# A change to a kernel

A Trainium2 kernel in raw Bass. Each change is traced through the code before it is run; then its result is given, and at the end why.

## The inputs

From the reference program:

~~~python
kernel_name = 'mk_audio_tower_d1_tok_audfeat768_r4_ad7947'
~~~

The reference program's inputs, by name, type and shape:

~~~text
x: float32 [32, 375, 192]
L0_tok_gamma: float32 [192]
L0_tok_beta: float32 [192]
L0_tok_w: float32 [192]
L0_tok_b: float32 [1]
L0_attn_w_qkv: float32 [192, 576]
L0_attn_b_qkv: float32 [576]
L0_attn_w_l: float32 [12, 12]
L0_attn_b_l: float32 [12]
L0_attn_w_w: float32 [12, 12]
L0_attn_b_w: float32 [12]
L0_attn_w_proj: float32 [192, 192]
L0_attn_b_proj: float32 [192]
L0_ffn_router_w: float32 [8, 192]
L0_ffn_Wg: float32 [8, 768, 192]
L0_ffn_Wu: float32 [8, 768, 192]
L0_ffn_Wd: float32 [8, 192, 768]
~~~

## The kernel

This version passes the check below. Parts that the changes do not touch are left out, as marked.

~~~python
import concourse.bass as bass
from concourse import mybir
from contextlib import ExitStack
F32 = mybir.dt.float32
F32R = mybir.dt.float32r
U32 = mybir.dt.uint32
I32 = mybir.dt.int32
ALU = mybir.AluOpType
ACT = mybir.ActivationFunctionType
AX = mybir.AxisListType
B, N, C = 32, 375, 192
KEEP = int(N * 0.7)
H, D = 12, 16
E, F = 8, 768
EPS = 1e-5
SCALE = D ** -0.5
TPP = 3
NP = N // TPP
XW = C + 2
GROUPS = 4
BG = B // GROUPS
TILE = 88
SIZES = [TILE, TILE, KEEP - 2 * TILE]
CH = C // 2
ROWS = H * KEEP
RT = -(-ROWS // 128)
P_RING = 4
CA = 128
CB = C - CA
LAG_T, LAG_LO, LAG_AV, LAG_ACC = 2, 3, 4, 5
def rows_of(r):
    return min(128, ROWS - 128 * r)
def last_tile(h):
    return (KEEP * (h + 1) - 1) // 128
def last_head(r):
    return (128 * r + rows_of(r) - 1) // KEEP
def before(r, ring):
    if r >= ring:
        return r - ring + 1
    return max(q for q in range(RT) if q % ring == r % ring) + 1 - RT
HEAD_PARTS = [(h, 0, h * D) for h in range(CA // D)] + \
    [(h, 1, h * D - CA + twice) for h in range(CA // D, H) for twice in (0, CB)]
W_LOADS = 8 + H + 2 * len(HEAD_PARTS)
BL_PARTS = [(g, r, max(g * KEEP - 128 * r, 0), min((g + 1) * KEEP - 128 * r, 128))
            for g in range(H) for r in range(g * KEEP // 128, last_tile(g) + 1)]
T = B * KEEP
REGION = -(-T // 128) * 128
TILES = (2 * T + E * 127) // 128
TILES += TILES % 2
SLOTS = -(-(E * REGION + (TILES + 2) * 128) // 128 ** 2) * 128 ** 2
HF = F // 2
COLS = B * 3
def build(nc, x, gamma, beta, tok_w, tok_b, w_qkv, b_qkv, w_l, b_l, w_w, b_w, w_proj, b_proj,
          router_wT, WgT, WuT, WdT, out, xs, who, n_rows):
    outer = ExitStack()
    with outer:
        outer.enter_context(nc.allow_non_contiguous_dma(reason="biases and slot numbers"))
        def sem(name):
            return outer.enter_context(nc.semaphore(name))
        def alloc(ctx, name, shape, dt=F32):
            return ctx.enter_context(nc.sbuf_tensor(name, shape, dt))
        def sb(name, shape, dt=F32):
            return alloc(outer, name, shape, dt)
        bank = [outer.enter_context(nc.psum_tensor(f"bank{i}", [128, 512], F32)) for i in range(8)]
        ident = sb("ident", [128, 128])
# ... lines 66 to 70 left out
        tile_e = sb("tile_e", [1, TILES + 2], I32)
        tile_at = sb("tile_at", [1, TILES + 2], I32)
        att = ExitStack()
        wq = alloc(att, "wq", [CH, 2, 3 * C])
        bqk = alloc(att, "bqk", [CH, 4])
        bv = alloc(att, "bv", [TILE, C])
        wl = alloc(att, "wl", [CH, 2, H])
        bl = alloc(att, "bl", [128, RT])
        ww = alloc(att, "ww", [128, 2, H])
        bw = alloc(att, "bw", [128, 2])
# ... lines 81 to 103 left out
        earlier = alloc(sel, "earlier", [NP, TPP, N])
# ... lines 105 to 110 left out
        place = alloc(sel, "place", [NP, 2, TPP], U32)
        sel.close()
        x_in = alloc(att, "x_in", [TILE, 3, XW])
        hn = alloc(att, "hn", [TILE, 3, C])
        hnT = alloc(att, "hnT", [CH, 2, KEEP])
        qs = alloc(att, "qs", [CH, 2, KEEP])
        kT = alloc(att, "kT", [CH, 2 * 2 * KEEP])
        v = alloc(att, "v", [TILE, 3, C])
        vb = alloc(att, "vb", [128, 2])
        qh = alloc(att, "qh", [CH, 2, ROWS])
        vs = alloc(att, "vs", [TILE, 3, 2 * CA + 4 * CB], F32R)
        nmax = alloc(att, "nmax", [128, RT])
        nbias = alloc(att, "nbias", [128, RT])
        zsum = alloc(att, "zsum", [128, RT])
        rz = alloc(att, "rz", [128, RT])
        prob = alloc(att, "prob", [128, P_RING, 3 * TILE])
# ... lines 127 to 177 left out
        dve_passed, pool_passed = sem("dve_passed"), sem("pool_passed")
# ... lines 179 to 189 left out
        w_loaded, ww_loaded = sem("w_loaded"), sem("ww_loaded")
# ... lines 191 to 193 left out
        x_res_loaded, x_res_ready = sem("x_res_loaded"), sem("x_res_ready")
        hn_ready, hnT_psum, hnT_ready = sem("hn_ready"), sem("hnT_psum"), sem("hnT_ready")
        q_psum, qs_ready, k_psum, kT_ready = sem("q_psum"), sem("qs_ready"), sem("k_psum"), sem("kT_ready")
        v_psum, v_ready, vb_psum, vb_ready = sem("v_psum"), sem("v_ready"), sem("vb_psum"), sem("vb_ready")
        vhi_ready, vlo_ready = sem("vhi_ready"), sem("vlo_ready")
        qh_ready = sem("qh_ready")
        s_psum, max_done, bias_ready = sem("s_psum"), sem("max_done"), sem("bias_ready")
        exp_done, rz_done, prob_ready = sem("exp_done"), sem("rz_done"), sem("prob_ready")
        t_psum, p_hi_ready, p_lo_ready = sem("t_psum"), sem("p_hi_ready"), sem("p_lo_ready")
        u_psum, acc_done = sem("u_psum"), sem("acc_done")
        proj_psum, hres_ready, n2_ready = sem("proj_psum"), sem("hres_ready"), sem("n2_ready")
        ve_ready, pow_ready = sem("ve_ready"), sem("pow_ready")
# ... lines 206 to 208 left out
        slots_ready, ids_sent = sem("slots_ready"), sem("ids_sent")
# ... lines 210 to 226 left out
            def __init__(self, eng, signal, per):
                self.eng, self.sem, self.per, self.n, self.base = eng, signal, per, 0, 0
            def start(self, n):
                self.base, self.n = n * self.per, 0
            def mark(self, ins):
                self.n += 1
                ins.then_inc(self.sem, 1)
            def sync(self, apart=None):
                if apart is not None:
                    wait_apart(self.eng, self.sem, self.base + self.n, apart)
                else:
                    self.eng.wait_ge(self.sem, self.base + self.n)
            def link(self, ins):
                self.mark(ins)
                self.sync()
            def end(self):
                assert self.n == self.per, (self.n, self.per)
        def wait_apart(eng, signal, value, passed):
            eng.wait_ge(signal, value)
            eng.sem_inc(passed, 1)
        def wait(eng, signal, value):
            if not isinstance(value, int) or value > 0:
                eng.wait_ge(signal, value)
        def batches(eng, body):
            body(0, False, True, True)
            with eng.Fori(1, B - 1) as b:
                body(b, True, True, True)
            body(B - 1, True, True, False)
            body(B, True, False, False)
        def tok_rows(b, t):
            return bass.ds(b * KEEP + TILE * t, SIZES[t])
        PROJ, N2T, ROUTE, POS = 7, 14, 16, 19
        HN, HNT, QQ, KK, VV, VB = 0, 2, 4, 5, 9, 11
        def lagging(b, r, lag, prev, this):
            if r >= lag:
                return [(b, r - lag)] if this else []
            return [(b - 1, r - lag + RT)] if prev else []
        def lagging_heads(b, r, lag, prev, this):
            return [(bb, h, j) for j in range(2) for bb, q in lagging(b, r, lag + j, prev, this)
                    for h in range(H) if last_tile(h) == q]
        @block.sync
        def _(sp):
# ... lines 269 to 272 left out
                for b in range(g * BG, g * BG + BG):
                    sp.dma_start(xe4[:, b, :, 0:C], xv[:, b]).then_inc(x_loaded[g], 16)
            half_rows = w_proj[CA:C, :]
            for dst, src in ((wq[:], w_qkv.rearrange("(j p) n -> p j n", p=CH)),
                             (wp[:, 0, :], w_proj[0:CA, :]), (wp[0:CB, 1, :], half_rows), (wp[CB:CA, 1, :], half_rows),
                             (rw[:], router_wT.rearrange("(j p) n -> p j n", p=CH)),
                             (bqk[:], b_qkv[0:2 * C].rearrange("(j p) -> p j", p=CH)),
                             (bv[:], b_qkv[2 * C:3 * C].partition_broadcast(TILE)),
                             (bp[:], b_proj.partition_broadcast(TILE))):
                sp.dma_start(dst, src).then_inc(w_loaded, 16)
            for hd in range(H):
                p, j = hd * D % CH, hd * D // CH
                sp.dma_start(wl[p:p + D, j, :], w_l[hd].partition_broadcast(D)).then_inc(w_loaded, 16)
            for hd, j, p in HEAD_PARTS:
                sp.dma_start(ww[p:p + D, j, :], w_w[:, hd].partition_broadcast(D)).then_inc(w_loaded, 16)
                sp.dma_start(bw[p:p + D, j:j + 1], b_w[hd:hd + 1].partition_broadcast(D)).then_inc(w_loaded, 16)
            for g, r, lo, hi in BL_PARTS:
                sp.dma_start(bl[lo:hi, r:r + 1], b_l[g:g + 1].partition_broadcast(hi - lo)).then_inc(bl_loaded, 16)
# ... lines 291 to 310 left out
            def body(b, prev, this, nxt):
                if nxt:
                    sp.wait_ge(x_in_used, b + 1)
                    load_x(b + 1)
                if prev:
                    store(b - 1)
                if this:
                    load_res(b)
# ... lines 319 to 339 left out
        def _(pool):
# ... lines 341 to 389 left out
            def v_lo(b):
                pool.wait_ge(vhi_ready, b + 1)
                pool.tensor_tensor(vs[:, :, CA:2 * CA], v[:, :, 0:CA], vs[:, :, 0:CA].bitcast(F32), ALU.subtract)
                pool.tensor_tensor(vs[:, :, 2 * CA + CB:2 * CA + 2 * CB], v[:, :, CA:C],
                                   vs[:, :, 2 * CA:2 * CA + CB].bitcast(F32), ALU.subtract).then_inc(vlo_ready, 1)
            def residual(b):
                pool.wait_ge(x_res_loaded, 32 * b + 32)
                for t in range(3):
                    n = SIZES[t]
                    ins = pool.tensor_tensor(x_res[0:n, t, :], x_res[0:n, t, :], bp[0:n, :], ALU.add)
                ins.then_inc(x_res_ready, 1)
            def inv_std(b):
                pool.wait_ge(ve_ready, b + 1)
                pool.tensor_tensor(ra[:], ve[:], half[:], ALU.pow).then_inc(pow_ready, 1)
            def send_ids(b):
                wait_apart(pool, slots_ready, b + 1, pool_passed)
                for t in range(3):
                    n = SIZES[t]
                    for k in range(2):
                        pool.indirect_dma_start(out=who, out_offset=bass.IndirectOffsetOnAxis(ap=slot_u[0:n, k, t:t + 1], axis=0),
                                                in_=who_out[0:n, k, t, :], in_offset=None).then_inc(ids_sent, 16)
            def body(b, prev, this, nxt):
                if this:
                    v_lo(b)
                if prev:
                    inv_std(b - 1)
                if this:
                    residual(b)
                if prev:
                    send_ids(b - 1)
                    pool.wait_ge(ids_sent, 16 * 6 * b)
                    pool.sem_inc(ids_free, 1)
            pool.wait_ge(ids_zeroed, 48)
            pool.sem_inc(ids_free, 1)
            batches(pool, body)
            pool.wait_ge(ids_sent, 16 * 6 * B)
            pool.sem_inc(att_over, 1)
            pool.wait_ge(att_over, 4)
# ... lines 428 to 468 left out
        def _(act):
# ... lines 470 to 483 left out
            with act.Fori(1, B // 2) as i:
                spread(i)
            act.wait_ge(prep_ready, 1)
            def hnT_out(b):
                act.wait_ge(hnT_psum, b + 1)
                for j in range(2):
                    ins = nc.scalar.activation(hnT[:, j, :], bank[6 + j][0:CH, 0:KEEP], ACT.Copy)
                ins.then_inc(hnT_ready, 1)
            def n2T_out(b):
                act.wait_ge(n2T_psum, b + 1)
                for j in range(2):
                    ins = nc.scalar.activation(n2T[:, j, :], bank[6 + j][0:CH, 0:KEEP], ACT.Copy)
                ins.then_inc(n2T_ready, 1)
            def q_head(b, g):
                for j in range(2):
                    ins = nc.scalar.activation(qh[:, j, g * KEEP:(g + 1) * KEEP], qs[:, j, :], ACT.Copy,
                                               scale=wl[:, j, g:g + 1])
                ins.then_inc(qh_ready, 1)
            def exp_out(b, r):
                n = rows_of(r)
                act.wait_ge(bias_ready, b * RT + r + 1)
                wait(act, t_psum, b * RT + before(r, P_RING))
                nc.scalar.activation(prob[0:n, r % P_RING, 0:KEEP], bank[r % 2][0:n, 0:KEEP], ACT.Exp,
                                     bias=nbias[0:n, r:r + 1], accum_out=zsum[0:n, r:r + 1]).then_inc(exp_done, 1)
            def p_hi_out(b, r):
                n = rows_of(r)
                act.wait_ge(t_psum, b * RT + r + 1)
                nc.scalar.activation(p_hi[:, :, 128 * r:128 * r + n],
                                     bank[2 + r % 2][0:TILE, 0:384].rearrange("p (t q) -> p t q", t=3)[:, :, 0:n],
                                     ACT.Copy).then_inc(p_hi_ready, 1)
# ... lines 514 to 519 left out
            def soft2(b):
                act.wait_ge(dl_ready, b + 1)
                nc.scalar.activation(ed[:], dl[:], ACT.Exp).then_inc(ed_ready, 1)
            def body(b, prev, this, nxt):
                for r in range(RT):
                    if this:
                        exp_out(b, r)
                    for bb, q in lagging(b, r, LAG_T, prev, this):
                        p_hi_out(bb, q)
                    if this and r == LAG_ACC:
                        v_hi(b)
                    if nxt and r == HNT:
                        hnT_out(b + 1)
                    if prev and r == N2T:
                        n2T_out(b - 1)
                    if prev and r == ROUTE + 1:
                        soft2(b - 1)
                    heads = [g for g in range(H) if nxt and max(last_tile(g), QQ + 1) + 1 == r]
                    for g in heads:
                        if g == 0:
                            act.wait_ge(qs_ready, b + 2)
                        act.wait_ge(s_psum, b * RT + last_tile(g) + 1)
                        q_head(b + 1, g)
                    if this and r == 0 and prev:
                        act.wait_ge(s_psum, b * RT)
                        q_head(b, H - 1)
            hnT_out(0)
            act.wait_ge(qs_ready, 1)
            for g in range(H):
                q_head(0, g)
            batches(act, body)
            act.wait_ge(n2T_ready, B)
            act.sem_inc(att_over, 1)
            act.wait_ge(att_over, 4)
            def gate(i, k):
                act.wait_ge(gu_psum, 2 * i + k + 1)
# ... lines 556 to 576 left out
        def _(pe):
# ... lines 578 to 587 left out
            def hnT_in(b):
                pe.wait_ge(hn_ready, b + 1)
                wait(pe, pos_used, b - 1)
                for j in range(2):
                    for t in range(3):
                        n = SIZES[t]
                        ins = pe.transpose(bank[6 + j][0:CH, TILE * t:TILE * t + n], hn[0:n, t, j * CH:(j + 1) * CH], ident[0:n, 0:n])
                ins.then_inc(hnT_psum, 1)
            def qk_in(b, which, signal):
                for c in range(2):
                    for k in range(2):
                        ins = pe.matmul(bank[6 + c][0:CH, 0:KEEP], wq[:, k, which * C + c * CH:which * C + (c + 1) * CH], hnT[:, k, :],
                                        start=(k == 0), stop=(k == 1))
                ins.then_inc(signal, 1)
            def v_in(b):
                for t in range(3):
                    n = SIZES[t]
                    dst = bank[6 + t // 2][0:n, (t % 2) * C:(t % 2) * C + C]
                    for k in range(2):
                        ins = pe.matmul(dst, hnT[:, k, TILE * t:TILE * t + n], wq[:, k, 2 * C:3 * C], start=(k == 0), stop=(k == 1))
                ins.then_inc(v_psum, 1)
            def vb_in(b):
                pe.wait_ge(v_ready, b + 1)
                for j, (c, m) in enumerate(((0, CA), (CA, CB))):
                    for t in range(3):
                        ins = pe.matmul(bank[6][0:m, j:j + 1], v[:, t, c:c + m], ones[0:TILE, 0:1], start=(t == 0), stop=(t == 2))
                ins.then_inc(vb_psum, 1)
            def scores(b, r):
                n = rows_of(r)
                if r == 0:
                    pe.wait_ge(kT_ready, b + 1)
                pe.wait_ge(qh_ready, b * H + last_head(r) + 1)
                wait(pe, exp_done, b * RT + before(r, 2))
                for k in range(2):
                    ins = pe.matmul(bank[r % 2][0:n, 0:KEEP], qh[:, k, 128 * r:128 * r + n],
                                    kT[:, bass.ds((b & 1) * 2 * KEEP + k * KEEP, KEEP)], start=(k == 0), stop=(k == 1))
                ins.then_inc(s_psum, 1)
            def turn(b, r):
                n = rows_of(r)
                pe.wait_ge(prob_ready, b * RT + r + 1)
                wait(pe, p_lo_ready, b * RT + before(r, 2))
                for t in range(3):
                    ins = pe.transpose(bank[2 + r % 2][0:TILE, 128 * t:128 * t + n], prob[0:n, r % P_RING, TILE * t:TILE * t + TILE], ident[0:n, 0:n])
                ins.then_inc(t_psum, 1)
# ... lines 632 to 670 left out
            def body(b, prev, this, nxt):
                for r in range(RT):
                    if this:
                        scores(b, r)
                    for bb, q in lagging(b, r, LAG_T, prev, this):
                        turn(bb, q)
                    for bb, h, j in lagging_heads(b, r, LAG_AV, prev, this):
                        av(bb, h, j)
                    if nxt and r == HNT:
                        hnT_in(b + 1)
                    if nxt and r == QQ:
                        pe.wait_ge(hnT_ready, b + 2)
                        qk_in(b + 1, 0, q_psum)
                    if nxt and r == KK:
                        pe.wait_ge(qs_ready, b + 2)
                        qk_in(b + 1, 1, k_psum)
                    if prev and r == PROJ:
                        if nxt:
                            pe.wait_ge(kT_ready, b + 2)
                        proj(b - 1)
                    if nxt and r == VV:
                        if prev:
                            pe.wait_ge(hres_ready, b)
                        else:
                            pe.wait_ge(kT_ready, b + 2)
                        v_in(b + 1)
                    if nxt and r == VB:
                        vb_in(b + 1)
                    if prev and r == N2T:
                        if nxt:
                            pe.wait_ge(vb_ready, b + 2)
                        n2T_in(b - 1)
                    if prev and r == ROUTE:
                        route_in(b - 1)
                    if prev and r == POS:
                        pos_in(b - 1)
            pe.wait_ge(prep_ready, 1)
            pe.wait_ge(w_loaded, 16 * W_LOADS)
            hnT_in(0)
            pe.wait_ge(hnT_ready, 1)
            qk_in(0, 0, q_psum)
            pe.wait_ge(qs_ready, 1)
            qk_in(0, 1, k_psum)
            pe.wait_ge(kT_ready, 1)
# ... lines 715 to 750 left out
            def expert(i):
                return pe.value_load(tile_e[0:1, bass.ds(i, 1)], min_val=0, max_val=E - 1)
# ... lines 753 to 771 left out
        def _(dve):
# ... lines 773 to 834 left out
            dve.wait_ge(prep_ready, 1)
            dve.wait_ge(w_loaded, 16 * W_LOADS)
            def hn_make(b):
                dve.wait_ge(x_in_loaded, 32 * b + 32)
                wait(dve, hnT_psum, b)
                for t in range(3):
                    n = SIZES[t]
                    ins = dve.tensor_scalar(hn[0:n, t, :], x_in[0:n, t, 0:C], x_in[0:n, t, C:C + 1], x_in[0:n, t, C + 1:C + 2],
                                            ALU.subtract, ALU.mult)
                ins.then_inc(hn_ready, 1)
                dve.wait_ge(hn_ready, b + 1)
                dve.sem_inc(x_in_used, 1)
            def q_out(b):
                dve.wait_ge(q_psum, b + 1)
                wait(dve, qh_ready, b * H)
                for c in range(2):
                    ins = dve.tensor_scalar(qs[:, c, :], bank[6 + c][0:CH, 0:KEEP], bqk[:, c:c + 1], SCALE, ALU.add, ALU.mult)
                ins.then_inc(qs_ready, 1)
            def k_out(b):
                dve.wait_ge(k_psum, b + 1)
                for c in range(2):
                    ins = dve.tensor_scalar(kT[:, bass.ds((b & 1) * 2 * KEEP + c * KEEP, KEEP)], bank[6 + c][0:CH, 0:KEEP], bqk[:, 2 + c:3 + c], None, ALU.add)
                ins.then_inc(kT_ready, 1)
            def v_out(b):
                dve.wait_ge(v_psum, b + 1)
                wait(dve, vlo_ready, b)
                for t in range(3):
                    n = SIZES[t]
                    ins = dve.tensor_tensor(v[0:n, t, :], bank[6 + t // 2][0:n, (t % 2) * C:(t % 2) * C + C], bv[0:n, :], ALU.add)
                ins.then_inc(v_ready, 1)
            def vb_out(b):
                dve.wait_ge(vb_psum, b + 1)
                wait(dve, acc_done, 2 * ((b - 1) * H + 1))
                dve.tensor_tensor(vb[:, 0:1], bank[6][:, 0:1], bw[:, 0:1], ALU.mult)
                dve.tensor_tensor(vb[0:CB, 1:2], bank[6][0:CB, 1:2], bw[0:CB, 1:2], ALU.mult).then_inc(vb_ready, 1)
# ... lines 870 to 873 left out
            def row_bias(b, r):
                n = rows_of(r)
                dve.wait_ge(max_done, b * RT + r + 1)
                dve.tensor_scalar(nbias[0:n, r:r + 1], nmax[0:n, r:r + 1], bl[0:n, r:r + 1], bl[0:n, r:r + 1],
                                  ALU.subtract, ALU.add).then_inc(bias_ready, 1)
            def row_recip(b, r):
                n = rows_of(r)
                dve.wait_ge(exp_done, b * RT + r + 1)
                dve.reciprocal(rz[0:n, r:r + 1], zsum[0:n, r:r + 1]).then_inc(rz_done, 1)
            def row_scale(b, r):
                n = rows_of(r)
                dve.wait_ge(rz_done, b * RT + r + 1)
                dve.tensor_scalar(prob[0:n, r % P_RING, 0:KEEP], prob[0:n, r % P_RING, 0:KEEP], rz[0:n, r:r + 1], None, ALU.mult).then_inc(prob_ready, 1)
            def p_lo_out(b, r):
                n = rows_of(r)
                at = slice(128 * r, 128 * r + n)
                dve.wait_ge(p_hi_ready, b * RT + r + 1)
                dve.tensor_tensor(p_lo[:, :, at], bank[2 + r % 2][0:TILE, 0:384].rearrange("p (t q) -> p t q", t=3)[:, :, 0:n],
                                  p_hi[:, :, at].bitcast(F32), ALU.subtract).then_inc(p_lo_ready, 1)
            def accumulate(b, h, j):
                if h == 0 and j == 0:
                    wait(dve, proj_psum, b)
                    dve.wait_ge(vb_ready, b + 1)
                dve.wait_ge(u_psum, 2 * (b * H + h) + j + 1)
                if h == 0:
                    ins = dve.tensor_scalar(oT[:, j, :], bank[4 + j][:, 0:KEEP], ww[:, j, h:h + 1], vb[:, j:j + 1], ALU.mult, ALU.add)
                else:
                    dve.wait_ge(acc_done, 2 * (b * H + h) + j - 1)
                    ins = dve.scalar_tensor_tensor(out=oT[:, j, :], in0=bank[4 + j][:, 0:KEEP], scalar=ww[:, j, h:h + 1],
                                                   in1=oT[:, j, :], op0=ALU.mult, op1=ALU.add)
                ins.then_inc(acc_done, 1)
# ... lines 905 to 926 left out
            def n2_out(b):
                c = post_c
                dve.wait_ge(pow_ready, b + 1)
                c.link(dve.tensor_tensor(rb[:], ra[:], ra[:], ALU.mult))
                c.link(dve.tensor_tensor(rb[:], rb[:], ve[:], ALU.mult))
                c.link(dve.tensor_scalar(rb[:], rb[:], -0.5, 0.5, ALU.mult, ALU.add))
                c.link(dve.tensor_tensor(rb[:], rb[:], ra[:], ALU.mult))
                c.link(dve.tensor_tensor(rb[:], rb[:], ra[:], ALU.add))
                dve.wait_ge(n_stored, 32 * b + 32)
                for t in range(2):
                    c.mark(dve.tensor_scalar(n2[:, t, :], hres[:, t, :], mv2[:, t, 0:1], rb[:, t:t + 1], ALU.subtract, ALU.mult))
                dve.tensor_scalar(n2[:, 2, :], hres[:, 2, :], mv2[:, 2, 0:1], rb[:, 2:3], ALU.subtract, ALU.mult).then_inc(n2_ready, 1)
                c.end()
            def route_out(b):
# ... lines 941 to 945 left out
                c.sync(dve_passed)
                for t in range(3):
                    c.mark(dve.max(mx[:, t, :], lg[:, t, :]))
                c.sync(dve_passed)
                for t in range(3):
                    c.mark(dve.max_index(ix[:, t, :], mx[:, t, :], lg[:, t, :]))
                c.link(dve.tensor_tensor(dl[:], mx[:, :, 1], mx[:, :, 0], ALU.subtract))
                dve.sem_inc(dl_ready, 1)
                c.link(dve.tensor_copy(ixf[:], ix[:, :, 0:2]))
                for k in range(2):
                    c.mark(dve.tensor_tensor(oh[:, k], iota8[:], ixf[:, :, k:k + 1].to_broadcast([TILE, 3, E]), ALU.is_equal))
                c.sync()
                c.link(dve.tensor_tensor(ohs[:], oh[:, 0], oh[:, 1], ALU.add))
                c.link(dve.tensor_tensor(ohs[:], ohs[:], valid[:], ALU.mult))
                dve.sem_inc(oh_ready, 1)
# ... lines 961 to 982 left out
            def body(b, prev, this, nxt):
                for r in range(RT):
                    if this:
                        row_max(b, r)
                    for bb, q in lagging(b, r, 1, prev, this):
                        row_recip(bb, q)
                    if this:
                        row_bias(b, r)
                    for bb, q in lagging(b, r, 1, prev, this):
                        row_scale(bb, q)
                    for bb, q in lagging(b, r, LAG_LO, prev, this):
                        p_lo_out(bb, q)
                    for bb, h, j in lagging_heads(b, r, LAG_ACC, prev, this):
                        accumulate(bb, h, j)
                    if nxt and r == HN:
                        hn_make(b + 1)
                    if nxt and r == QQ + 1:
                        q_out(b + 1)
                    if nxt and r == KK + 1:
                        k_out(b + 1)
                    if prev and r == PROJ + 1:
                        hres_out(b - 1)
                    if prev and r == PROJ + 3:
                        n2_out(b - 1)
                    if nxt and r == VV + 1:
                        v_out(b + 1)
                    if nxt and r == VB + 1:
                        vb_out(b + 1)
                    if prev and r == ROUTE + 1:
                        route_out(b - 1)
                    if prev and r == POS + 1:
                        slot_out(b - 1)
            dve.wait_ge(bl_loaded, 16 * len(BL_PARTS))
            hn_make(0)
            q_out(0)
            k_out(0)
            v_out(0)
            vb_out(0)
            batches(dve, body)
# ... lines 1022 to 1026 left out
            L = tb_c.link
# ... lines 1028 to 1076 left out
def kernel(x, L0_tok_gamma, L0_tok_beta, L0_tok_w, L0_tok_b, L0_attn_w_qkv, L0_attn_b_qkv, L0_attn_w_l,
# ... lines 1078 to 1082 left out
    def up(w):
        return np.ascontiguousarray(np.transpose(np.asarray(w).reshape(E * F, 2, CH), (2, 1, 0)))
# ... lines 1085 to 1094 left out
    ins = [nc.dram_tensor(name, a.shape, mybir.dt.from_np(a.dtype), kind="ExternalInput").ap() for name, a in arrays.items()]
    out = nc.dram_tensor("out", (T + 128, C), F32, kind="ExternalOutput").ap()
    xs = nc.dram_tensor("xs", (B * N, XW), F32, kind="Internal").ap()
    who = nc.dram_tensor("who", (SLOTS, 2), U32, kind="Internal").ap()
    n_rows = nc.dram_tensor("n_rows", (T + 128, C), F32, kind="Internal").ap()
# ... lines 1100 to 1103 left out
~~~

## The check

Each version is built for the chip and then run in the instruction-level simulator with its race detector on. The run must end, and the outputs must be finite and agree with the reference within bounds. A version can fail by a data race, a semaphore race, a deadlock, NaN or inf, wrong values, a read of memory that it has not written, or a refusal by the build. The simulator fills memory that was never written with NaN and refuses most reads of bytes that still belong to an earlier tile. The race detector takes semaphore waits and drains, with what follows from them, as order. Queue order serves between TensorE's matmuls and transposes, except in the row-tile case below; on another engine it does not order a compute instruction's write after an earlier compute instruction's read, whatever the distance. It also counts as data races, when nothing orders them, two engines on one PSUM bank and 32-partition quadrant, reads included; two matmuls from different row tiles of one tiling mode into one bank and quadrant; and two Pool instructions in which different Q7 cores both read or both write the same 16 partitions, the cores being counted from each operand's start partition. A wait on an engine's compute instruction covers its earlier compute instructions. Most reads of SBUF or PSUM bytes last written under another tensor's name are refused, padding included.

## Change 1, to the kernel above

~~~diff
--- before.py
+++ after.py
@@ -24,9 +24,10 @@
 CH = C // 2
 ROWS = H * KEEP
 RT = -(-ROWS // 128)
-P_RING = 4
+P_RING = 5
 CA = 128
 CB = C - CA
+DUP = CA + 2 * CB
 LAG_T, LAG_LO, LAG_AV, LAG_ACC = 2, 3, 4, 5
 def rows_of(r):
     return min(128, ROWS - 128 * r)
@@ -40,7 +41,7 @@
     return max(q for q in range(RT) if q % ring == r % ring) + 1 - RT
 HEAD_PARTS = [(h, 0, h * D) for h in range(CA // D)] + \
     [(h, 1, h * D - CA + twice) for h in range(CA // D, H) for twice in (0, CB)]
-W_LOADS = 8 + H + 2 * len(HEAD_PARTS)
+W_LOADS = 9 + 8 + 3 * len(HEAD_PARTS)
 BL_PARTS = [(g, r, max(g * KEEP - 128 * r, 0), min((g + 1) * KEEP - 128 * r, 128))
             for g in range(H) for r in range(g * KEEP // 128, last_tile(g) + 1)]
 T = B * KEEP
@@ -71,10 +72,11 @@
         tile_e = sb("tile_e", [1, TILES + 2], I32)
         tile_at = sb("tile_at", [1, TILES + 2], I32)
         att = ExitStack()
-        wq = alloc(att, "wq", [CH, 2, 3 * C])
-        bqk = alloc(att, "bqk", [CH, 4])
+        w_raw = alloc(att, "w_raw", [128, 2, 3 * C])
+        wq = alloc(att, "wq", [128, 4, 2 * DUP + C], F32R)
+        bqk = alloc(att, "bqk", [128, 4])
         bv = alloc(att, "bv", [TILE, C])
-        wl = alloc(att, "wl", [CH, 2, H])
+        wl = alloc(att, "wl", [128, 2, H])
         bl = alloc(att, "bl", [128, RT])
         ww = alloc(att, "ww", [128, 2, H])
         bw = alloc(att, "bw", [128, 2])
@@ -111,14 +113,15 @@
         place = alloc(sel, "place", [NP, 2, TPP], U32)
         sel.close()
         x_in = alloc(att, "x_in", [TILE, 3, XW])
-        hn = alloc(att, "hn", [TILE, 3, C])
-        hnT = alloc(att, "hnT", [CH, 2, KEEP])
-        qs = alloc(att, "qs", [CH, 2, KEEP])
-        kT = alloc(att, "kT", [CH, 2 * 2 * KEEP])
+        hn = alloc(att, "hn", [TILE, 3, DUP])
+        hnT = alloc(att, "hnT", [128, 3, KEEP], F32R)
+        qs = alloc(att, "qs", [128, 2, KEEP])
+        kT = alloc(att, "kT", [128, 2 * 4 * KEEP], F32R)
         v = alloc(att, "v", [TILE, 3, C])
         vb = alloc(att, "vb", [128, 2])
-        qh = alloc(att, "qh", [CH, 2, ROWS])
+        qh = alloc(att, "qh", [128, 3, ROWS], F32R)
         vs = alloc(att, "vs", [TILE, 3, 2 * CA + 4 * CB], F32R)
+        q_full = alloc(att, "q_full", [128, 2, KEEP])
         nmax = alloc(att, "nmax", [128, RT])
         nbias = alloc(att, "nbias", [128, RT])
         zsum = alloc(att, "zsum", [128, RT])
@@ -196,9 +199,11 @@
         q_psum, qs_ready, k_psum, kT_ready = sem("q_psum"), sem("qs_ready"), sem("k_psum"), sem("kT_ready")
         v_psum, v_ready, vb_psum, vb_ready = sem("v_psum"), sem("v_ready"), sem("vb_psum"), sem("vb_ready")
         vhi_ready, vlo_ready = sem("vhi_ready"), sem("vlo_ready")
-        qh_ready = sem("qh_ready")
+        qh_hi, qh_lo_a, qh_lo_b = sem("qh_hi"), sem("qh_lo_a"), sem("qh_lo_b")
+        bq_ready, q_full_ready = sem("bq_ready"), sem("q_full_ready")
+        w_hi_ready, w_lo_ready, hnT_hi, kT_hi = sem("w_hi_ready"), sem("w_lo_ready"), sem("hnT_hi"), sem("kT_hi")
         s_psum, max_done, bias_ready = sem("s_psum"), sem("max_done"), sem("bias_ready")
-        exp_done, rz_done, prob_ready = sem("exp_done"), sem("rz_done"), sem("prob_ready")
+        exp_done, rz_ready, prob_ready = sem("exp_done"), sem("rz_ready"), sem("prob_ready")
         t_psum, p_hi_ready, p_lo_ready = sem("t_psum"), sem("p_hi_ready"), sem("p_lo_ready")
         u_psum, acc_done = sem("u_psum"), sem("acc_done")
         proj_psum, hres_ready, n2_ready = sem("proj_psum"), sem("hres_ready"), sem("n2_ready")
@@ -253,14 +258,24 @@
                 body(b, True, True, True)
             body(B - 1, True, True, False)
             body(B, True, False, False)
+        def w_blocks(j):
+            pairs = []
+            for i in range(2):
+                pairs.append((lambda w, c=i * DUP: w[:, c:c + CA], w_raw[:, j, i * C:i * C + CA]))
+                pairs.append((lambda w, c=i * DUP + CA: w[:, c:c + 2 * CB].rearrange("p (a q) -> p a q", a=2),
+                              w_raw[:, j, i * C + CA:i * C + C].unsqueeze(1).to_broadcast([128, 2, CB])))
+            pairs.append((lambda w: w[:, 2 * DUP:2 * DUP + C], w_raw[:, j, 2 * C:3 * C]))
+            return pairs
         def tok_rows(b, t):
             return bass.ds(b * KEEP + TILE * t, SIZES[t])
-        PROJ, N2T, ROUTE, POS = 7, 14, 16, 19
-        HN, HNT, QQ, KK, VV, VB = 0, 2, 4, 5, 9, 11
+        PROJ, N2T, ROUTE, POS = 7, 14, 16, 20
+        HN, HNT, QQ, KK, VV, VB = 0, 1, 3, 5, 9, 11
         def lagging(b, r, lag, prev, this):
             if r >= lag:
                 return [(b, r - lag)] if this else []
             return [(b - 1, r - lag + RT)] if prev else []
+        def head_slot(g):
+            return max(last_tile(g), QQ + 1) + 1
         def lagging_heads(b, r, lag, prev, this):
             return [(bb, h, j) for j in range(2) for bb, q in lagging(b, r, lag + j, prev, this)
                     for h in range(H) if last_tile(h) == q]
@@ -273,17 +288,19 @@
                 for b in range(g * BG, g * BG + BG):
                     sp.dma_start(xe4[:, b, :, 0:C], xv[:, b]).then_inc(x_loaded[g], 16)
             half_rows = w_proj[CA:C, :]
-            for dst, src in ((wq[:], w_qkv.rearrange("(j p) n -> p j n", p=CH)),
+            for dst, src in ((w_raw[:, 0, :], w_qkv[0:CA, :]), (w_raw[0:CB, 1, :], w_qkv[CA:C, :]),
+                             (w_raw[CB:CA, 1, :], w_qkv[CA:C, :]),
                              (wp[:, 0, :], w_proj[0:CA, :]), (wp[0:CB, 1, :], half_rows), (wp[CB:CA, 1, :], half_rows),
                              (rw[:], router_wT.rearrange("(j p) n -> p j n", p=CH)),
-                             (bqk[:], b_qkv[0:2 * C].rearrange("(j p) -> p j", p=CH)),
                              (bv[:], b_qkv[2 * C:3 * C].partition_broadcast(TILE)),
                              (bp[:], b_proj.partition_broadcast(TILE))):
                 sp.dma_start(dst, src).then_inc(w_loaded, 16)
-            for hd in range(H):
-                p, j = hd * D % CH, hd * D // CH
+            for i in range(2):
+                for p, j, c in ((0, 0, 0), (CB, 0, CB), (0, 1, CA), (CB, 1, CA)):
+                    sp.dma_start(bqk[p:p + CB, 2 * i + j:2 * i + j + 1],
+                                 b_qkv[i * C + c:i * C + c + CB].rearrange("(p o) -> p o", o=1)).then_inc(w_loaded, 16)
+            for hd, j, p in HEAD_PARTS:
                 sp.dma_start(wl[p:p + D, j, :], w_l[hd].partition_broadcast(D)).then_inc(w_loaded, 16)
-            for hd, j, p in HEAD_PARTS:
                 sp.dma_start(ww[p:p + D, j, :], w_w[:, hd].partition_broadcast(D)).then_inc(w_loaded, 16)
                 sp.dma_start(bw[p:p + D, j:j + 1], b_w[hd:hd + 1].partition_broadcast(D)).then_inc(w_loaded, 16)
             for g, r, lo, hi in BL_PARTS:
@@ -392,15 +409,25 @@
                 pool.tensor_tensor(vs[:, :, CA:2 * CA], v[:, :, 0:CA], vs[:, :, 0:CA].bitcast(F32), ALU.subtract)
                 pool.tensor_tensor(vs[:, :, 2 * CA + CB:2 * CA + 2 * CB], v[:, :, CA:C],
                                    vs[:, :, 2 * CA:2 * CA + CB].bitcast(F32), ALU.subtract).then_inc(vlo_ready, 1)
+                pool.wait_ge(vlo_ready, b + 1)
+            def q_lo(b, g):
+                wait_apart(pool, qh_hi, b * H + g + 1, pool_passed)
+                at = slice(g * KEEP, (g + 1) * KEEP)
+                pool.tensor_scalar(q_full[CB:CA, g % 2, :], qs[CB:CA, 1, :], wl[CB:CA, 1, g:g + 1], None, ALU.mult).then_inc(q_full_ready, 1)
+                pool.wait_ge(q_full_ready, b * H + g + 1)
+                pool.tensor_tensor(qh[CB:CA, 2, at], q_full[CB:CA, g % 2, :], qh[CB:CA, 2, at].bitcast(F32), ALU.subtract).then_inc(qh_lo_b, 1)
+                pool.wait_ge(qh_lo_b, b * H + g + 1)
             def residual(b):
                 pool.wait_ge(x_res_loaded, 32 * b + 32)
                 for t in range(3):
                     n = SIZES[t]
                     ins = pool.tensor_tensor(x_res[0:n, t, :], x_res[0:n, t, :], bp[0:n, :], ALU.add)
                 ins.then_inc(x_res_ready, 1)
+                pool.wait_ge(x_res_ready, b + 1)
             def inv_std(b):
                 pool.wait_ge(ve_ready, b + 1)
                 pool.tensor_tensor(ra[:], ve[:], half[:], ALU.pow).then_inc(pow_ready, 1)
+                pool.wait_ge(pow_ready, b + 1)
             def send_ids(b):
                 wait_apart(pool, slots_ready, b + 1, pool_passed)
                 for t in range(3):
@@ -409,18 +436,31 @@
                         pool.indirect_dma_start(out=who, out_offset=bass.IndirectOffsetOnAxis(ap=slot_u[0:n, k, t:t + 1], axis=0),
                                                 in_=who_out[0:n, k, t, :], in_offset=None).then_inc(ids_sent, 16)
             def body(b, prev, this, nxt):
+                def next_q_lo(heads):
+                    if nxt:
+                        for g in heads:
+                            q_lo(b + 1, g)
+                if this and prev:
+                    q_lo(b, H - 1)
                 if this:
                     v_lo(b)
+                next_q_lo(range(3))
                 if prev:
                     inv_std(b - 1)
+                next_q_lo(range(3, 7))
                 if this:
                     residual(b)
+                next_q_lo(range(7, 10))
                 if prev:
                     send_ids(b - 1)
+                next_q_lo(range(10, 11))
+                if prev:
                     pool.wait_ge(ids_sent, 16 * 6 * b)
                     pool.sem_inc(ids_free, 1)
             pool.wait_ge(ids_zeroed, 48)
             pool.sem_inc(ids_free, 1)
+            for g in range(H):
+                q_lo(0, g)
             batches(pool, body)
             pool.wait_ge(ids_sent, 16 * 6 * B)
             pool.sem_inc(att_over, 1)
@@ -487,8 +527,26 @@
             def hnT_out(b):
                 act.wait_ge(hnT_psum, b + 1)
                 for j in range(2):
-                    ins = nc.scalar.activation(hnT[:, j, :], bank[6 + j][0:CH, 0:KEEP], ACT.Copy)
-                ins.then_inc(hnT_ready, 1)
+                    ins = nc.scalar.activation(hnT[:, 2 * j, :], bank[6 + j][:, 0:KEEP], ACT.Copy)
+                ins.then_inc(hnT_hi, 1)
+            def q_out(b):
+                act.wait_ge(q_psum, b + 1)
+                wait(act, qh_lo_a, b * H)
+                wait(act, qh_lo_b, b * H)
+                for j in range(2):
+                    ins = nc.scalar.activation(qs[:, j, :], bank[6 + j][:, 0:KEEP], ACT.Identity, bias=bqk[:, j:j + 1], scale=SCALE)
+                ins.then_inc(qs_ready, 1)
+            def k_out(b):
+                act.wait_ge(k_psum, b + 1)
+                for j in range(2):
+                    ins = nc.scalar.activation(kT[:, bass.ds((b & 1) * 4 * KEEP + 2 * j * KEEP, KEEP)], bank[6 + j][:, 0:KEEP],
+                                               ACT.Identity, bias=bqk[:, 2 + j:3 + j])
+                ins.then_inc(kT_hi, 1)
+            def row_scale(b, r):
+                n = rows_of(r)
+                act.wait_ge(rz_ready, b * RT + r + 1)
+                nc.scalar.activation(prob[0:n, r % P_RING, 0:KEEP], prob[0:n, r % P_RING, 0:KEEP], ACT.Copy,
+                                     scale=rz[0:n, r:r + 1]).then_inc(prob_ready, 1)
             def n2T_out(b):
                 act.wait_ge(n2T_psum, b + 1)
                 for j in range(2):
@@ -496,9 +554,9 @@
                 ins.then_inc(n2T_ready, 1)
             def q_head(b, g):
                 for j in range(2):
-                    ins = nc.scalar.activation(qh[:, j, g * KEEP:(g + 1) * KEEP], qs[:, j, :], ACT.Copy,
+                    ins = nc.scalar.activation(qh[:, 2 * j, g * KEEP:(g + 1) * KEEP], qs[:, j, :], ACT.Copy,
                                                scale=wl[:, j, g:g + 1])
-                ins.then_inc(qh_ready, 1)
+                ins.then_inc(qh_hi, 1)
             def exp_out(b, r):
                 n = rows_of(r)
                 act.wait_ge(bias_ready, b * RT + r + 1)
@@ -524,6 +582,8 @@
                 for r in range(RT):
                     if this:
                         exp_out(b, r)
+                    for bb, q in lagging(b, r, 1, prev, this):
+                        row_scale(bb, q)
                     for bb, q in lagging(b, r, LAG_T, prev, this):
                         p_hi_out(bb, q)
                     if this and r == LAG_ACC:
@@ -532,10 +592,13 @@
                         hnT_out(b + 1)
                     if prev and r == N2T:
                         n2T_out(b - 1)
-                    if prev and r == ROUTE + 1:
+                    if prev and r == ROUTE + 2:
                         soft2(b - 1)
-                    heads = [g for g in range(H) if nxt and max(last_tile(g), QQ + 1) + 1 == r]
-                    for g in heads:
+                    if nxt and r == QQ + 1:
+                        q_out(b + 1)
+                    if nxt and r == KK + 1:
+                        k_out(b + 1)
+                    for g in [g for g in range(H) if nxt and head_slot(g) == r]:
                         if g == 0:
                             act.wait_ge(qs_ready, b + 2)
                         act.wait_ge(s_psum, b * RT + last_tile(g) + 1)
@@ -543,7 +606,15 @@
                     if this and r == 0 and prev:
                         act.wait_ge(s_psum, b * RT)
                         q_head(b, H - 1)
+            act.wait_ge(w_loaded, 16 * W_LOADS)
+            act.wait_ge(bq_ready, 1)
+            for j in range(2):
+                for dst, src in w_blocks(j):
+                    ins = nc.scalar.activation(dst(wq[:, 2 * j]), src, ACT.Copy)
+            ins.then_inc(w_hi_ready, 1)
             hnT_out(0)
+            q_out(0)
+            k_out(0)
             act.wait_ge(qs_ready, 1)
             for g in range(H):
                 q_head(0, g)
@@ -591,20 +662,23 @@
                 for j in range(2):
                     for t in range(3):
                         n = SIZES[t]
-                        ins = pe.transpose(bank[6 + j][0:CH, TILE * t:TILE * t + n], hn[0:n, t, j * CH:(j + 1) * CH], ident[0:n, 0:n])
+                        ins = pe.transpose(bank[6 + j][:, TILE * t:TILE * t + n], hn[0:n, t, j * CA:(j + 1) * CA], ident[0:n, 0:n])
                 ins.then_inc(hnT_psum, 1)
+            HN_PRODUCTS = ((CA, 0, 0), (CA, 0, 1), (CA, 1, 0), (CA, 2, 2), (CB, 3, 2))
             def qk_in(b, which, signal):
                 for c in range(2):
-                    for k in range(2):
-                        ins = pe.matmul(bank[6 + c][0:CH, 0:KEEP], wq[:, k, which * C + c * CH:which * C + (c + 1) * CH], hnT[:, k, :],
-                                        start=(k == 0), stop=(k == 1))
+                    at = which * DUP + c * CA
+                    for n, (rows, w, x) in enumerate(HN_PRODUCTS):
+                        ins = pe.matmul(bank[6 + c][:, 0:KEEP], wq[0:rows, w, at:at + CA], hnT[0:rows, x, :],
+                                        start=(n == 0), stop=(n == len(HN_PRODUCTS) - 1))
                 ins.then_inc(signal, 1)
             def v_in(b):
                 for t in range(3):
                     n = SIZES[t]
                     dst = bank[6 + t // 2][0:n, (t % 2) * C:(t % 2) * C + C]
-                    for k in range(2):
-                        ins = pe.matmul(dst, hnT[:, k, TILE * t:TILE * t + n], wq[:, k, 2 * C:3 * C], start=(k == 0), stop=(k == 1))
+                    for i, (rows, w, x) in enumerate(HN_PRODUCTS):
+                        ins = pe.matmul(dst, hnT[0:rows, x, TILE * t:TILE * t + n], wq[0:rows, w, 2 * DUP:2 * DUP + C],
+                                        start=(i == 0), stop=(i == len(HN_PRODUCTS) - 1))
                 ins.then_inc(v_psum, 1)
             def vb_in(b):
                 pe.wait_ge(v_ready, b + 1)
@@ -616,11 +690,13 @@
                 n = rows_of(r)
                 if r == 0:
                     pe.wait_ge(kT_ready, b + 1)
-                pe.wait_ge(qh_ready, b * H + last_head(r) + 1)
+                pe.wait_ge(qh_lo_a, b * H + last_head(r) + 1)
+                pe.wait_ge(qh_lo_b, b * H + last_head(r) + 1)
                 wait(pe, exp_done, b * RT + before(r, 2))
-                for k in range(2):
-                    ins = pe.matmul(bank[r % 2][0:n, 0:KEEP], qh[:, k, 128 * r:128 * r + n],
-                                    kT[:, bass.ds((b & 1) * 2 * KEEP + k * KEEP, KEEP)], start=(k == 0), stop=(k == 1))
+                products = ((CA, 0, 0), (CA, 1, 0), (CA, 0, 1), (CA, 2, 2), (CB, 2, 3))
+                for i, (rows, q, k) in enumerate(products):
+                    ins = pe.matmul(bank[r % 2][0:n, 0:KEEP], qh[0:rows, q, 128 * r:128 * r + n],
+                                    kT[0:rows, bass.ds((b & 1) * 4 * KEEP + k * KEEP, KEEP)], start=(i == 0), stop=(i == len(products) - 1))
                 ins.then_inc(s_psum, 1)
             def turn(b, r):
                 n = rows_of(r)
@@ -707,6 +783,7 @@
             pe.wait_ge(prep_ready, 1)
             pe.wait_ge(w_loaded, 16 * W_LOADS)
             hnT_in(0)
+            pe.wait_ge(w_lo_ready, 1)
             pe.wait_ge(hnT_ready, 1)
             qk_in(0, 0, q_psum)
             pe.wait_ge(qs_ready, 1)
@@ -839,21 +916,29 @@
                 wait(dve, hnT_psum, b)
                 for t in range(3):
                     n = SIZES[t]
-                    ins = dve.tensor_scalar(hn[0:n, t, :], x_in[0:n, t, 0:C], x_in[0:n, t, C:C + 1], x_in[0:n, t, C + 1:C + 2],
-                                            ALU.subtract, ALU.mult)
+                    mean, rstd = x_in[0:n, t, C:C + 1], x_in[0:n, t, C + 1:C + 2]
+                    dve.tensor_scalar(hn[0:n, t, 0:CA], x_in[0:n, t, 0:CA], mean, rstd, ALU.subtract, ALU.mult)
+                    ins = dve.tensor_scalar(hn[0:n, t, CA:DUP].rearrange("p (a q) -> p a q", a=2),
+                                            x_in[0:n, t, CA:C].unsqueeze(1).to_broadcast([n, 2, CB]), mean, rstd, ALU.subtract, ALU.mult)
                 ins.then_inc(hn_ready, 1)
                 dve.wait_ge(hn_ready, b + 1)
                 dve.sem_inc(x_in_used, 1)
-            def q_out(b):
-                dve.wait_ge(q_psum, b + 1)
-                wait(dve, qh_ready, b * H)
-                for c in range(2):
-                    ins = dve.tensor_scalar(qs[:, c, :], bank[6 + c][0:CH, 0:KEEP], bqk[:, c:c + 1], SCALE, ALU.add, ALU.mult)
-                ins.then_inc(qs_ready, 1)
-            def k_out(b):
-                dve.wait_ge(k_psum, b + 1)
-                for c in range(2):
-                    ins = dve.tensor_scalar(kT[:, bass.ds((b & 1) * 2 * KEEP + c * KEEP, KEEP)], bank[6 + c][0:CH, 0:KEEP], bqk[:, 2 + c:3 + c], None, ALU.add)
+            def hnT_lo(b):
+                dve.wait_ge(hnT_hi, b + 1)
+                dve.tensor_tensor(hnT[:, 1, :], bank[6][:, 0:KEEP], hnT[:, 0, :].bitcast(F32), ALU.subtract)
+                dve.tensor_tensor(hnT[CB:CA, 2, :], bank[7][CB:CA, 0:KEEP], hnT[CB:CA, 2, :].bitcast(F32), ALU.subtract).then_inc(hnT_ready, 1)
+            def q_lo(b, g):
+                dve.wait_ge(qh_hi, b * H + g + 1)
+                at = slice(g * KEEP, (g + 1) * KEEP)
+                dve.scalar_tensor_tensor(out=qh[:, 1, at], in0=qs[:, 0, :], scalar=wl[:, 0, g:g + 1],
+                                         in1=qh[:, 0, at].bitcast(F32), op0=ALU.mult, op1=ALU.subtract).then_inc(qh_lo_a, 1)
+            def k_lo(b):
+                dve.wait_ge(kT_hi, b + 1)
+                for j, n in enumerate((CA, CB)):
+                    at = (b & 1) * 4 * KEEP + 2 * j * KEEP
+                    ins = dve.scalar_tensor_tensor(out=kT[0:n, bass.ds(at + KEEP, KEEP)], in0=bank[6 + j][0:n, 0:KEEP],
+                                                   scalar=bqk[0:n, 2 + j:3 + j], in1=kT[0:n, bass.ds(at, KEEP)].bitcast(F32),
+                                                   op0=ALU.add, op1=ALU.subtract)
                 ins.then_inc(kT_ready, 1)
             def v_out(b):
                 dve.wait_ge(v_psum, b + 1)
@@ -879,11 +964,7 @@
             def row_recip(b, r):
                 n = rows_of(r)
                 dve.wait_ge(exp_done, b * RT + r + 1)
-                dve.reciprocal(rz[0:n, r:r + 1], zsum[0:n, r:r + 1]).then_inc(rz_done, 1)
-            def row_scale(b, r):
-                n = rows_of(r)
-                dve.wait_ge(rz_done, b * RT + r + 1)
-                dve.tensor_scalar(prob[0:n, r % P_RING, 0:KEEP], prob[0:n, r % P_RING, 0:KEEP], rz[0:n, r:r + 1], None, ALU.mult).then_inc(prob_ready, 1)
+                dve.reciprocal(rz[0:n, r:r + 1], zsum[0:n, r:r + 1]).then_inc(rz_ready, 1)
             def p_lo_out(b, r):
                 n = rows_of(r)
                 at = slice(128 * r, 128 * r + n)
@@ -932,6 +1013,8 @@
                 c.link(dve.tensor_scalar(rb[:], rb[:], -0.5, 0.5, ALU.mult, ALU.add))
                 c.link(dve.tensor_tensor(rb[:], rb[:], ra[:], ALU.mult))
                 c.link(dve.tensor_tensor(rb[:], rb[:], ra[:], ALU.add))
+            def n2_write(b):
+                c = post_c
                 dve.wait_ge(n_stored, 32 * b + 32)
                 for t in range(2):
                     c.mark(dve.tensor_scalar(n2[:, t, :], hres[:, t, :], mv2[:, t, 0:1], rb[:, t:t + 1], ALU.subtract, ALU.mult))
@@ -946,6 +1029,8 @@
                 c.sync(dve_passed)
                 for t in range(3):
                     c.mark(dve.max(mx[:, t, :], lg[:, t, :]))
+            def route_b(b):
+                c = route_c
                 c.sync(dve_passed)
                 for t in range(3):
                     c.mark(dve.max_index(ix[:, t, :], mx[:, t, :], lg[:, t, :]))
@@ -954,6 +1039,8 @@
                 c.link(dve.tensor_copy(ixf[:], ix[:, :, 0:2]))
                 for k in range(2):
                     c.mark(dve.tensor_tensor(oh[:, k], iota8[:], ixf[:, :, k:k + 1].to_broadcast([TILE, 3, E]), ALU.is_equal))
+            def route_d(b):
+                c = route_c
                 c.sync()
                 c.link(dve.tensor_tensor(ohs[:], oh[:, 0], oh[:, 1], ALU.add))
                 c.link(dve.tensor_tensor(ohs[:], ohs[:], valid[:], ALU.mult))
@@ -988,34 +1075,51 @@
                         row_recip(bb, q)
                     if this:
                         row_bias(b, r)
-                    for bb, q in lagging(b, r, 1, prev, this):
-                        row_scale(bb, q)
                     for bb, q in lagging(b, r, LAG_LO, prev, this):
                         p_lo_out(bb, q)
                     for bb, h, j in lagging_heads(b, r, LAG_ACC, prev, this):
                         accumulate(bb, h, j)
                     if nxt and r == HN:
                         hn_make(b + 1)
-                    if nxt and r == QQ + 1:
-                        q_out(b + 1)
+                    if nxt and r == HNT:
+                        hnT_lo(b + 1)
                     if nxt and r == KK + 1:
-                        k_out(b + 1)
+                        k_lo(b + 1)
+                    for g in range(H):
+                        if head_slot(g) + 1 == r and nxt:
+                            q_lo(b + 1, g)
+                        if head_slot(g) + 1 == RT + r and this and prev:
+                            q_lo(b, g)
                     if prev and r == PROJ + 1:
                         hres_out(b - 1)
                     if prev and r == PROJ + 3:
                         n2_out(b - 1)
+                    if prev and r == PROJ + 4:
+                        n2_write(b - 1)
                     if nxt and r == VV + 1:
                         v_out(b + 1)
                     if nxt and r == VB + 1:
                         vb_out(b + 1)
                     if prev and r == ROUTE + 1:
                         route_out(b - 1)
+                    if prev and r == ROUTE + 2:
+                        route_b(b - 1)
+                    if prev and r == ROUTE + 3:
+                        route_d(b - 1)
                     if prev and r == POS + 1:
                         slot_out(b - 1)
             dve.wait_ge(bl_loaded, 16 * len(BL_PARTS))
+            dve.tensor_scalar(bqk[:, 0:2], bqk[:, 0:2], SCALE, None, ALU.mult).then_inc(bq_ready, 1)
             hn_make(0)
-            q_out(0)
-            k_out(0)
+            dve.wait_ge(w_hi_ready, 1)
+            for j in range(2):
+                for dst, src in w_blocks(j):
+                    ins = dve.tensor_tensor(dst(wq[:, 2 * j + 1]), src, dst(wq[:, 2 * j]).bitcast(F32), ALU.subtract)
+            ins.then_inc(w_lo_ready, 1)
+            hnT_lo(0)
+            k_lo(0)
+            for g in range(H):
+                q_lo(0, g)
             v_out(0)
             vb_out(0)
             batches(dve, body)
~~~

### Trace

1. The hunks, in order.
- `P_RING` 4→5; `DUP` = 128 + 2·64 = 256.
- `W_LOADS` = 9 + 8 + 3·16 = 65.
- New `w_raw`; `wq` becomes F32R [128,4,704]; `bqk`, `wl` go to 128 partitions.
- `hn` [88,3,256], `hnT` F32R [128,3,262], `qs`, `kT` F32R [128,2096], `qh` F32R [128,3,3144], new `q_full`.
- Semaphores `qh_hi`, `qh_lo_a`, `qh_lo_b`, `bq_ready`, `q_full_ready`, `w_hi_ready`, `w_lo_ready`, `hnT_hi`, `kT_hi`, `rz_ready`.
- `w_blocks`, `head_slot`; HNT 1, QQ 3, POS 20.
- SP: loads of `w_raw`, `bqk`, `wl`.
- Pool: `q_lo` on partitions 64–127, self-waits, new body order.
- ACT: `hnT_out`, `q_out`, `k_out`, `row_scale`, `q_head`, weight-hi copies; `soft2` at r=18.
- PE: five-product matmuls into banks 6, 7, 0, 1.
- DVE: `hn_make`, `hnT_lo`, `q_lo`, `k_lo`; `n2_out` and `route_out` split; scaling of `bqk`.

2. Numbers. KEEP = 262, ROWS = 3144, RT = 25, `rows_of(24)` = 72. `last_tile(g)` = 2,4,6,8,10,12,14,16,18,20,22,24. `head_slot(g)` = 5,5,7,9,…,23,25. The SP issues 9 tuples, 2·4 `bqk` loads and 3·16 head loads: 65, equal to `W_LOADS`. The space total cannot be formed, since many allocations are left out; `qh` grows from 25,152 to 37,728 bytes per partition.

3. Head 11 on DVE and Pool. `head_slot(11) + 1 == RT + r` gives r=1, so DVE runs `q_lo(b, 11)` at r=1 of body b, after ACT's `q_head(b, 11)` at r=0. `scores(b, r)` first needs head 11 at r=22 (`last_head(22)` = 2943//262 = 11). `qh_lo_a` rises in head order, 12 per batch. The prologue does 12 for b=0, where `prev` is False. The counts agree.

4. Deadlock on the new waits? PE at r=3 waits `hnT_ready`, which DVE's `hnT_lo(b+1)` raises at r=1 after `hnT_hi` (ACT r=1), after `hnT_psum` (PE r=1), after `hn_ready` (DVE r=0). ACT `q_out(b+1)` at r=4 waits `qh_lo_a`, `qh_lo_b` ≥ 12(b+1), which come from DVE r=1 and the head of the Pool body. The Pool body needs `q_lo(b,10)` (ACT r=23) and `slots_ready` (DVE r=21) from the previous body. Inside the Pool body, `inv_std` follows heads 0–2 (ACT r=7) and serves DVE r=10. `v_out(b+1)` waits `vlo_ready`, raised after ACT r=5. `load_res`, `store`, `hres_out` and `v_hi` are partly left out. No cycle appears among the printed lines.

5. Banks 6/7 with ACT and DVE both reading. `hnT_lo` waits `hnT_hi`, so it starts after both ACT copies. PE's `qk_in` waits `hnT_ready`. `k_lo` waits `kT_hi`; `proj` and `v_in` follow `pe.wait_ge(kT_ready, b + 2)`. `qk_in(…,1,…)` waits `qs_ready`, now raised by ACT after its reads. Each pair of engines on these banks is ordered.

6. Overwrites of `qs`, `qh`, `hnT`, `kT`.
- `q_out` waits both lo counts, which follow `qh_hi`, so the ACT, DVE and Pool reads of `qs` are all covered.
- `q_head(b+1,g)` waits `s_psum` past `last_tile(g)`; those matmuls waited `qh_lo_a/b` of head g.
- `hnT_out(b+1)` waits `hnT_psum`, a later TensorE instruction than `v_in(b)`.
- `kT` parity: `k_psum` for b+1 follows the scores of b−1 on PE.

These four close.

7. `prob` ring and `row_scale`. `before(r,5)` for r<5: q%5==r has maximum 20+r, so r=0 gives 21−25 = −4, i.e. `t_psum ≥ 25b−4`, the turn of tile 20 of b−1, which used slot 0. For r=7 it gives 3: tile 2, slot 2. `row_scale` waits `rz_ready` after `exp_done`; `turn` waits `prob_ready`. `rz[:, r]` is rewritten a batch later, after `exp_done`, a later ACT instruction. The ring is sound.

8. Arithmetic. `hnT` slot 2 is [hi_B; lo_B], `wq` slot 2 is [hi_B; hi_B], and slot 3 rows 0:64 holds lo_B. The products give hi·hi + hi·lo + lo·hi for both halves. `qh` slot 2 is [hi; lo] against `kT` slot 2 [hi; hi], plus (CB,2,3). ACT computes SCALE·x + bias with `bqk[:,0:2]` pre-scaled, behind `bq_ready`. `kT` slot 3 rows 64–127 are never written and never read. The values match.

9. Pool `q_lo` internally. Both instructions start every operand at partition 64. `q_full_ready` orders the write before the read, and `qh_lo_b` orders the read before the next write. The added self-waits order each Pool function against its neighbour. The semaphores have one incrementer each.

10. The split of `n2_out`. The five links and the later `c.mark`/`c.end()` keep their order. `hres_out(b)` falls a batch later, so `post_c` counts are unchanged. The head of `route_out` is left out; `route_b` and `route_d` follow at r=18, 19, before PE's `pos_in` at r=20 and after nothing else using `route_c` in the printed lines.

11. HNT moved from 2 to 1: what orders `hnT_in(b+1)` into banks 6/7? It waits `hn_ready` and `pos_used ≥ b`, from `slot_out(b−2)` counted b−1 for b≥2. Check: `hnT_in(b+1)` waits `pos_used ≥ (b+1)−1 = b`?? The line is `wait(pe, pos_used, b - 1)` with argument b+1, so the value is b. `slot_out(b−1)` runs at r=21 of body b, later than r=1, so b increments must exist by `slot_out(b−2)`, which yields b−1 plus an initial one. That increment is in lines left out; the relation is unaffected by moving r from 2 to 1, since no slot work lies at r=1 or 2. `hn_ready` also follows DVE's earlier bank reads.

12. Prologue. ACT's `w_blocks` copies wait `w_loaded`; DVE's lo pass waits `w_hi_ready`; PE waits `w_lo_ready`. `hn_make(0)` precedes that DVE wait, and ACT's copies need only `bq_ready`, so no cycle forms. Pool's `q_lo(0,g)` reads `wl` after `qh_hi`, which follows ACT's `w_loaded` wait. `hn`, `hnT`, `q_full` reuse bytes of the closed `sel` scope. ACT and DVE write them after `prep_ready`; Pool writes `q_full` after `qh_hi`, which follows it.

13. Legality. SBUF inputs of each DVE two-input instruction start on the same partition (64 with PSUM in0 in `hnT_lo`). Only one PSUM tensor input appears per instruction. `hnT_in`'s transposes write 128 partitions × ≤88 columns. The 64-row matmul after 128-row ones into one bank uses row position 0 in a different tiling mode, which the stated rule does not count. F32R matmuls have column counts 262 and 192 and stationary widths 128, 88, 86, 72. The Trainium skill does not say more on float32r shape limits or register-offset float32r operands in `kT`.

14. Weighing. No printed line gives a certain fault. The riskiest new access is ACT's rewrite of `qs` in `q_out` against the DVE and Pool readers of the previous batch's head 11, closed by `wait(act, qh_lo_a, b * H)` and `wait(act, qh_lo_b, b * H)`. Remaining risk lies in SBUF space and float32r operand rules at build. The version is expected to pass.

Verdict before the run: it passes the check (chance of passing: 62 in 100).

### Result

The version failed with a data race.

~~~text
RaceCondition: Serialization hazard (Pool instruction with Q7 core 4 reading SBUF partitions 64-79 then Pool instruction with Q7 core 0 reading SBUF partitions 64-79): the earlier instruction completes at semaphore $178 >= 96 and engine Pool has only waited for $178 >= 0 when the current instruction issues; two Q7 cores both reading, or both writing, the same 16 SBUF partitions at the same time can corrupt data and hang the Pool engine (seen on trn2 hardware). Make the Pool engine wait for the earlier instruction's completion before it issues the current one.
Earlier instruction:
I-755 :  PL DMACopy out=[dt.uint32@who_set:[[2, 98304], [1, 2]]] in=[dt.uint32@who_out_set+10:[[12, 86], [1, 2]], dt.uint32@slot_u_set+5:[[6, 86], [1, 1]], R[Pool_last_index_753]] queue=qPoolDynamic mode=Copy oob_is_err=True cce_op=AluOpType.bypass single_packet=False ant_dge_precooked=False  update:S[ids_sent]+=16
Current instruction:
I-760 :  PL TensorScalarPtr out=[dt.float32@q_full_set+33536:[[524, 64], [1, 262]]] in=[dt.float32@qs_set+33798:[[524, 64], [1, 262]], dt.float32@wl_set+1558:[[24, 64], [1, 1]]] op0=AluOpType.mult reverse0=False op1=AluOpType.bypass reverse1=False apply_transpose=False is_tensor_scalar_addr=False is_scalar_tensor_tensor=False is_tensor_tensor_scan=False negate_second_output=False  update:S[q_full_ready]++1
~~~

## Trying a fix

The message pairs I-755, a Pool DMA reading `slot_u` on partitions 0 to 85, with I-760, the multiply of `q_lo` reading `qs` and `wl` from partition 64. The offsets 10 and 5 fit the sixth DMA of `send_ids`. Cores are counted from each operand's start, so partitions 64-79 belong to core 4 in I-755 and core 0 in I-760. The count 96 is 16 * 6 for the first `send_ids(b - 1)`, in body 1; Pool had waited only for 0. Change 1 put `next_q_lo(range(10, 11))` between `send_ids(b - 1)` and the `ids_sent` wait. The waits on `qh_hi` and `slots_ready` say nothing of these DMAs. A repair can supply the full `ids_sent` count before head 10. Using the existing wait first adds no counter. The other printed `q_lo` calls follow a completion wait.

~~~diff
--- before.py
+++ after.py
@@ -454,8 +454,7 @@
                 if prev:
                     send_ids(b - 1)
-                next_q_lo(range(10, 11))
-                if prev:
                     pool.wait_ge(ids_sent, 16 * 6 * b)
                     pool.sem_inc(ids_free, 1)
+                next_q_lo(range(10, 11))
             pool.wait_ge(ids_zeroed, 48)
             pool.sem_inc(ids_free, 1)
~~~

All six DMAs of `send_ids(b - 1)` complete at 96 * b before `q_lo(b + 1, 10)` issues, and the next body's head 11 follows that too. Every count and allocation stays the same. The DMAs wait for nothing from head 10, and `ids_free` now rises before it, so no new cycle appears. The first stop came in body 1, so a later race or wrong values may still be hidden; the printed orders look closed, which favours a pass. Chance of passing: 82 in 100.

The patched version passed the check.

The run confirms that the `ids_sent` wait ahead of head 10 cures the fault; the patched version was not run on a chip. No count or allocation changes. Given up is the overlap of head 10 with the six id DMAs, which the rule forbids in any case. `ids_free` now rises before that head. The lines that wait on it are left out, so the try's "no new cycle appears" rested partly on them; the run ended with that order. The printed code shows no other place to mend.

## Why change 1 failed

The rule comes from the check: two Pool instructions in which different Q7 cores read the same 16 partitions count as a data race when nothing orders them, even where the tensors differ and nothing is written. Before the change, every printed Pool operand started at partition 0, and the `ids_sent` wait directly followed `send_ids`. The message reports corruption and hangs on trn2. The Trainium skill, "GPSIMD Engine Reference", says consecutive Pool instructions are no barrier between cores.

The trace in hindsight. Step 9 said "The added self-waits order each Pool function against its neighbour." That was false: it assumed that every Pool function ends in a self-wait. `v_lo`, `q_lo`, `residual` and `inv_std` do; `send_ids` gained none.

The step noted that `q_lo` operands start at partition 64, but never set that against the Q7-core rule stated in the check and the `[0:n]` operands of `send_ids`, with n of 88 or 86. Step 4 walked the Pool body only for deadlock.

Step 10 said `route_d` at r=19 precedes `pos_in` at r=20, which holds. Step 11 left the `pos_used` count resting on unprinted lines; the repair does not touch them. Step 14's "No printed line gives a certain fault" was false: the printed `send_ids`, the new order of the Pool body and the check's rule together gave this one. The trace named no fault at all.

To carry over. When a Pool instruction is inserted or moved in a Pool stream, list the Pool instructions before and after it, indirect DMAs included, that have an operand on the same partitions from another start partition. Where different Q7 cores would both read, or both write, the same 16 partitions, find what makes Pool wait for the earlier instruction's completion before the later one issues, even where the tensors differ.
